# A change to a kernel

A Trainium2 kernel in Tile. Each change is traced through the code before it is run; then its result is given, and at the end why.

## The inputs

From the reference program:

~~~python
kernel_name = 'mk_adaln_ffn_d1_seqx_r2_033c92'
~~~

The reference program's inputs, by name, type and shape:

~~~text
x: float32 [32, 128, 2048]
condB_codebook: float32 [32]
L0_cond_weight: float32 [2048, 2048]
L0_cond_scale_log: float32 [2048, 16, 1]
L0_cond_lora_A: float32 [64, 2048]
L0_cond_lora_B: float32 [2048, 64]
L0_ffn_W_base: float32 [2048, 2048]
L0_ffn_b_base: float32 [2048]
L0_ffn_A_w: float32 [16, 2048]
L0_ffn_B_w: float32 [2048, 16]
L0_ffn_router_w: float32 [8, 2048]
L0_ffn_cores: float32 [8, 16, 16]
~~~

## The kernel

This version passes the check below.

~~~python
from contextlib import ExitStack
import concourse.bass as bass
import concourse.tile as tile
from concourse import mybir
from concourse.bass import ts
from concourse.masks import make_identity
from concourse._compat import with_exitstack
F32 = mybir.dt.float32
BF16 = mybir.dt.bfloat16
U16 = mybir.dt.uint16
I32 = mybir.dt.int32
AF = mybir.ActivationFunctionType
ALU = mybir.AluOpType
AX = mybir.AxisListType
PSUM = bass.MemoryType.PSUM
DRAM = bass.MemoryType.DRAM
P = 128
BIG = 3.0e38
LORA_SCALE = 32.0 / 64.0
MIX_SCALE = 32.0 / 16.0
def quantizer_tables(nc, work, const, psum, cb):
    K = cb.shape[1]
    T = K - 1
    levels = K.bit_length() - 1
    assert K == 1 << levels
    top = work.tile([P, 1], F32, name="top")
    nc.vector.tensor_reduce(top, cb, AX.X, ALU.max, apply_absolute_value=True)
    nc.vector.tensor_scalar(top, top, 1e-8, None, ALU.max)
    rtop = work.tile([P, 1], F32, name="rtop")
    nc.vector.reciprocal(rtop, top)
    nc.vector.tensor_scalar(cb, cb, rtop, None, ALU.mult)
    t = work.tile([P, T], F32, name="t")
    nc.vector.tensor_tensor(t, cb[:, 0:T], cb[:, 1:K], ALU.add)
    nc.vector.tensor_scalar(t, t, 0.5, None, ALU.mult)
    lo = work.tile([P, 1], F32, name="lo0")
    hi = work.tile([P, 1], F32, name="hi0")
    nc.vector.memset(lo, -BIG)
    nc.vector.memset(hi, BIG)
    for d in range(levels):
        n = 1 << d
        first, apart = (K >> (d + 1)) - 1, K >> d
        node = t[:, first : first + (n - 1) * apart + 1 : apart]
        lo2 = work.tile([P, n, 2], F32, name=f"lo{d + 1}")
        hi2 = work.tile([P, n, 2], F32, name=f"hi{d + 1}")
        nc.vector.tensor_copy(lo2[:, :, 0], lo)
        nc.vector.tensor_tensor(lo2[:, :, 1], lo, node, ALU.max)
        nc.vector.tensor_tensor(hi2[:, :, 0], hi, node, ALU.min)
        nc.vector.tensor_copy(hi2[:, :, 1], hi)
        lo, hi = (a.rearrange("p n c -> p (n c)") for a in (lo2, hi2))
    before = work.tile([P, T, T], F32, name="before")
    nc.gpsimd.memset(before, 0.0)
    for m in range(1, T):
        nc.gpsimd.memset(before[:, m, 0:m], 1.0)
    place = work.tile([P, T], F32, name="place")
    nc.vector.tensor_reduce(place, before, AX.X, ALU.add)
    def inner(a, n):
        return a.unsqueeze(1).to_broadcast([P, n, a.shape[1]])
    def outer(a, n):
        return a.unsqueeze(2).to_broadcast([P, a.shape[1], n])
    less = work.tile([P, T, T], F32, name="less")
    nc.vector.tensor_tensor(less, inner(t, T), outer(t, T), ALU.is_equal)
    nc.vector.tensor_tensor(before, before, less, ALU.mult)
    nc.vector.tensor_tensor(less, inner(t, T), outer(t, T), ALU.is_lt)
    nc.vector.tensor_tensor(less, less, before, ALU.add)
    rank = work.tile([P, T], F32, name="rank")
    nc.vector.tensor_reduce(rank, less, AX.X, ALU.add)
    nc.vector.tensor_tensor(less, inner(rank, T), outer(place, T), ALU.is_equal)
    nc.vector.tensor_tensor(less, less, inner(t, T), ALU.mult)
    tsort = work.tile([P, T], F32, name="tsort")
    nc.vector.tensor_reduce(tsort, less, AX.X, ALU.add)
    leaf = work.tile([P, T, K], F32, name="leaf")
    below = work.tile([P, T, K], F32, name="below")
    nc.vector.tensor_tensor(leaf, outer(tsort, K), inner(lo, T), ALU.is_ge)
    nc.vector.tensor_tensor(below, outer(tsort, K), inner(hi, T), ALU.is_lt)
    nc.vector.tensor_tensor(leaf, leaf, below, ALU.mult)
    nc.vector.tensor_tensor(leaf, leaf, inner(cb, T), ALU.mult)
    step = psum.tile([P, T], F32, name="step")
    nc.vector.tensor_reduce(step, leaf, AX.X, ALU.add)
    neg_t = const.tile([P, T], F32, name="neg_t")
    nc.vector.tensor_scalar(neg_t, tsort, -1.0, 0.0, ALU.mult, ALU.add)
    return neg_t, step
def exp_exact(nc, work, out, x):
    shape = list(x.shape)
    v = nc.vector
    v.tensor_scalar(x, x, -87.0, 88.0, ALU.max, ALU.min)
    k = work.tile(shape, F32, name="exp_k")
    half = 1.5 * 2.0**23
    v.tensor_scalar(k, x, 1.44269504088896341, half, ALU.mult, ALU.add)
    v.tensor_scalar(k, k, half, None, ALU.subtract)
    r = work.tile(shape, F32, name="exp_r")
    v.scalar_tensor_tensor(r, k, -0.693359375, x, ALU.mult, ALU.add)
    v.scalar_tensor_tensor(r, k, 2.12194440e-4, r, ALU.mult, ALU.add)
    y = work.tile(shape, F32, name="exp_y")
    v.tensor_scalar(y, r, 1.9875691500e-4, None, ALU.mult)
    for c in (1.3981999507e-3, 8.3334519073e-3, 4.1665795894e-2, 1.6666665459e-1, 5.0000001201e-1):
        v.scalar_tensor_tensor(y, y, c, r, ALU.add, ALU.mult)
    v.tensor_tensor(y, y, r, ALU.mult)
    v.tensor_tensor(y, y, r, ALU.add)
    bits = work.tile(shape, I32, name="exp_bits")
    v.tensor_scalar(bits, k, 127.0, float(1 << 23), ALU.add, ALU.mult)
    v.scalar_tensor_tensor(out, y, 1.0, bits.bitcast(F32), ALU.add, ALU.mult)
@with_exitstack
def adaln_ffn_kernel(
    ctx: ExitStack,
    tc: tile.TileContext,
    xT: bass.AP,
    codebook: bass.AP,
    weight: bass.AP,
    scale_log: bass.AP,
    lora_A: bass.AP,
    lora_B: bass.AP,
    lora_BT: bass.AP,
    wbT: bass.AP,
    bias: bass.AP,
    raT: bass.AP,
    bwT: bass.AP,
    cores: bass.AP,
    outT: bass.AP,
):
    nc = tc.nc
    D, N = xT.shape
    NS, _, NM, _ = weight.shape
    NB = wbT.shape[0]
    OQ = wbT.shape[3]
    O = NB * OQ
    BC = OQ // 4
    NOB = O // P
    NI = D // P
    R = lora_A.shape[0]
    NRA = raT.shape[2]
    Q = bwT.shape[0]
    E = NRA - Q
    K = codebook.shape[0]
    T = K - 1
    F = NM * P
    RP = 32
    TG = 1024
    HT = TG // 2
    QT = TG // 4
    NG = N // TG
    NSUB = TG // P
    OUTER = [1, 5, 6, 2, 3, 7, 4]
    INNER = [1, 6, 2, 5, 7, 3, 4]
    slot = {m: i for i, m in enumerate(OUTER)}
    place = {m: i for i, m in enumerate((1, 2, 4, 5, 6, 3, 7))}
    NK = NS // 4
    HB = NK * 2
    strip = [j * NK + k for k in range(NK) for j in range(4)]
    const = ctx.enter_context(tc.tile_pool(name="const", bufs=1))
    dram = ctx.enter_context(tc.tile_pool(name="dram", bufs=1, space=DRAM))
    rac = const.tile([P, NS, RP], F32, name="rac")
    nc.gpsimd.memset(rac, 0.0)
    cb = const.tile([P, K], F32, name="cb")
    ident = const.tile([P, P], F32, name="ident")
    ones = const.tile([P, 1], F32, name="ones")
    accs = [const.tile([P, HT], F32, name=f"accs_{h}") for h in range(2)]
    cores_sb = const.tile([P, 4, RP], F32, name="cores_sb")
    bw_sb = const.tile([P, NOB // 4, P], F32, name="bw_sb")
    def constants():
        make_identity(nc, ident)
        nc.gpsimd.memset(cores_sb, 0.0)
        nc.gpsimd.tensor_copy(ones, ident[:, Q : Q + 1])
        for j in range(1, 4):
            nc.gpsimd.tensor_tensor(ones, ones, ident[:, RP * j + Q : RP * j + Q + 1], ALU.add)
        for j in range(4):
            nc.sync.dma_start(cores_sb[:, j, 0:Q], cores)
            for rows, what in ((slice(RP * j, RP * j + Q), bwT), (slice(RP * j + Q, RP * j + Q + 1), bias)):
                nc.sync.dma_start(bw_sb[rows], what.rearrange("q (n j p) -> q j n p", j=4, p=P)[:, j])
    wc_dram = [dram.tile([P, 4, NB, 4, BC], F32, name=f"wc_dram{g}") for g in range(NK)]
    s_dram = dram.tile([7, 7, P, NK, OQ], F32, name="s_dram")
    UP = {1: 0, 2: 1, 7: 2, 4: 3}
    MORE = {5: 0, 6: 1, 3: 2}
    PAIRS = [(1, 2), (7, 4), (5, 6), (3,)]
    cols = {}
    def columns(g, b, up, more):
        cols[g, b] = {
            "up": up.rearrange("p (j b a c) -> p j b a c", j=4, b=2, a=2),
            "more": more.rearrange("p (j b a c) -> p j b a c", j=3, b=2, a=2),
        }
    def fetch(g, b):
        for j in range(4):
            ih, col = j // 2, j % 2
            nc.sync.dma_start(
                cols[g, b]["up"][:, ih::2, col],
                wc_dram[g][:, j, b].rearrange("p (h a) c -> p h a c", a=2),
            )
    def outer_w(v, g, b):
        up, more = cols[g, b]["up"], cols[g, b]["more"]
        def t(out, in0, in1, op):
            out, in0, in1 = (x.rearrange("p b a c -> p (b a c)") for x in (out, in0, in1))
            v.tensor_tensor(out, in0, in1, op)
        t(more[:, 0], up[:, 2], up[:, 3], ALU.add)
        t(more[:, 1], more[:, 0], up[:, 0], ALU.subtract)
        t(up[:, 2], up[:, 0], up[:, 2], ALU.subtract)
        t(more[:, 2], up[:, 1], more[:, 1], ALU.subtract)
    def inner_w(v, z, w11, w21, w12, w22):
        v.tensor_tensor(z[:, :, 0], w21, w22, ALU.add)
        v.tensor_tensor(z[:, :, 1], z[:, :, 0], w11, ALU.subtract)
        v.tensor_tensor(z[:, :, 3], w11, w21, ALU.subtract)
        v.tensor_tensor(z[:, :, 2], w12, z[:, :, 1], ALU.subtract)
    def some(g, b, ms):
        which, at = ("up", UP) if ms[0] in UP else ("more", MORE)
        return cols[g, b][which][:, at[ms[0]] : at[ms[0]] + len(ms)]
    def inner_some(v, g, b, ms, z):
        z = z.rearrange("p (o m c) -> p o m c", o=2, m=4)
        y = some(g, b, ms)
        inner_w(v, z[:, 0 : len(ms)], *(y[:, :, c, a] for c in range(2) for a in range(2)))
        cols[g, b][ms] = z
    def put(g, b, ms, q=nc.sync):
        c = ts(b, BC)
        y, z = some(g, b, ms), cols[g, b][ms]
        step = slot[ms[-1]] - slot[ms[0]] or 1
        to = s_dram[slot[ms[0]] : slot[ms[-1]] + 1 : step].rearrange("k m p g o -> p k m g o")
        for n in range(len(ms)):
            q.dma_start(to[:, n, 1:3, g, c], y[:, n, 1])
            q.dma_start(to[:, n, 3:7, g, c], z[:, n])
        q.dma_start(to[:, :, 0, g, c], y[:, :, 0, 0])
    with ExitStack() as sa:
        sa.enter_context(tc.manual_schedule())
        lap = sa.enter_context(tc.tile_pool(name="lap", bufs=4))
        big = sa.enter_context(tc.tile_pool(name="big", bufs=1))
        wcp = sa.enter_context(tc.tile_pool(name="wcp", bufs=3))
        wpool = sa.enter_context(tc.tile_pool(name="wpool", bufs=2))
        psum_t = sa.enter_context(tc.tile_pool(name="psum_t", bufs=1, space=PSUM))
        psum_d = sa.enter_context(tc.tile_pool(name="psum_d", bufs=1, space=PSUM))
        psum_m = sa.enter_context(tc.tile_pool(name="psum_m", bufs=3, space=PSUM))
        psum_a = sa.enter_context(tc.tile_pool(name="psum_a", bufs=2, space=PSUM))
        acc = [psum_a.tile([P, HT], F32, tag="acc", name=f"acc_{h}") for h in range(2)]
        ca = sa.enter_context(tc.tile_pool(name="ca", bufs=1))
        scale = ca.tile([P, NS, NM], F32, name="scale")
        rscale = ca.tile([P, NS, NM], F32, name="rscale")
        lora_BT_sb = ca.tile([2 * R, 2, 4, P], F32, name="lora_BT_sb")
        zp = sa.enter_context(tc.tile_pool(name="zp", bufs=2))
        strips = {}
        def load_w(i):
            w = wpool.tile([P, NM, P], F32, tag="w", name=f"w_{i}")
            nc.sync.dma_start(w, weight[strip[i]])
            strips.setdefault(i, {})["w"] = w
        def load_la(i):
            la = lap.tile([2 * R, P], F32, tag="la", name=f"la_{i}")
            for h in range(2):
                nc.sync.dma_start(la[h * R : h * R + R], lora_A[:, ts(strip[i], P)])
            strips.setdefault(i, {})["la"] = la
        with tc.tile_pool(name="tables", bufs=1) as tables:
            log = tables.tile([P, NS * NM], F32, name="log")
            nc.scalar.dma_start(log, scale_log.rearrange("p s m -> p (s m)"))
            for h in range(2):
                nc.scalar.dma_start(
                    lora_BT_sb[h * R : h * R + R], lora_BT.rearrange("r (f h n p) -> r h f n p", h=2, n=4, p=P)[:, h]
                )
            nc.sync.dma_start(cb, codebook.partition_broadcast(P))
            load_w(0)
            for i in range(3):
                load_la(i)
            load_w(1)
            exp_exact(nc, tables, scale.rearrange("p s m -> p (s m)"), log)
            nc.vector.reciprocal(rscale, scale)
            neg_t, step = quantizer_tables(nc, tables, const, psum_t, cb)
        mpool = sa.enter_context(tc.tile_pool(name="mpool", bufs=2))
        ypool = sa.enter_context(tc.tile_pool(name="ypool", bufs=1))
        apool = sa.enter_context(tc.tile_pool(name="apool", bufs=3))
        spool = sa.enter_context(tc.tile_pool(name="spool", bufs=2))
        xsp = sa.enter_context(tc.tile_pool(name="xsp", bufs=4))
        cl = sa.enter_context(tc.tile_pool(name="cl", bufs=1))
        lora_B_sb = zp.tile([P, NM, R], F32, tag="z", name="lora_B_sb")
        nc.sync.dma_start(lora_B_sb, lora_B.rearrange("(m p) r -> p m r", p=P))
        NST = NB // 2
        wb = []
        for b in range(NST):
            t = big.tile([P, NM, OQ], F32, name=f"wb_{b}")
            for h in range(2):
                m = ts(h, NM // 2)
                (nc.sync if h == 0 else nc.scalar).dma_start(t[:, m, :], wbT[b][:, m, :])
            wb.append(t)
        ra_sb = cl.tile([P, NM, NRA], F32, name="ra_sb")
        nc.sync.dma_start(ra_sb, raT)
        NC = 4
        CM = NM // NC
        stream = [(b, c) for c in range(NC) for b in range(NST, NB)]
        stream += [(b, c) for b in range(NST, NB) for c in range(NC)] * NS
        pieces = []
        def load_piece(q=nc.sync):
            if len(pieces) < len(stream):
                b, c = stream[len(pieces)]
                t = wcp.tile([P, CM, OQ], F32, tag="wbp", name=f"wbp_{len(pieces)}")
                q.dma_start(t, wbT[b][:, ts(c, CM), :])
                pieces.append(t)
        for _ in range(3):
            load_piece()
        taken = iter(range(len(stream)))
        def delta(i, f):
            d = psum_d.tile([P, NM // 2, P], F32, tag="d", name=f"d_{i}_{f}")
            for n in range(4):
                for h in range(2):
                    rows = slice(h * R, h * R + R)
                    nc.tensor.matmul(
                        d[:, 4 * h + n, :], lora_BT_sb[rows, f, n, :], strips[i]["la"][rows],
                        start=True, stop=True,
                    )
            strips[i]["d"] = d
        def half(i, f, t):
            return strips[i][t][:, ts(f, NM // 2), :]
        def new_a(i):
            strips[i]["a"] = apool.tile([P, NM, P], F32, tag="a", name=f"a_{i}")
        def scaled(i, f):
            if f == 0:
                new_a(i)
            nc.scalar.mul(half(i, f, "a"), strips[i]["d"], LORA_SCALE)
        def normalize(i, f):
            w = half(i, f, "w")
            if i == 0:
                nc.vector.scalar_tensor_tensor(w, strips[i]["d"], LORA_SCALE, w, ALU.mult, ALU.add)
            else:
                nc.gpsimd.tensor_tensor(w, w, half(i, f, "a"), ALU.add)
            r = rscale[:, strip[i], ts(f, NM // 2)]
            nc.gpsimd.tensor_tensor(w, w, r.unsqueeze(2).to_broadcast([P, NM // 2, P]), ALU.mult)
        def first_level(i):
            a = strips[i]["a"]
            nc.gpsimd.tensor_copy(a.rearrange("p m i -> p (m i)"), cb[:, 0:1].to_broadcast([P, F]))
        def quantize(i, at):
            q = strips[i]["w"].rearrange("p m i -> p (m i)")
            a = strips[i]["a"].rearrange("p m i -> p (m i)")
            for r in range(T):
                above = mpool.tile([P, F], BF16, tag="above", name=f"above_{i}_{r}")
                nc.scalar.activation(above, q, AF.Relu, bias=neg_t[:, r : r + 1])
                nc.vector.copy_predicated(
                    a, above.bitcast(U16), step[:, r : r + 1].to_broadcast([P, F])
                )
                for do in at.get(r, []):
                    do()
        def straight_through(i):
            for h in range(2):
                m = ts(h, NM // 2)
                w, a = strips[i]["w"][:, m, :], strips[i]["a"][:, m, :]
                sc = scale[:, strip[i], m].unsqueeze(2).to_broadcast([P, NM // 2, P])
                v = nc.vector if i == NS - 1 and h == 0 else nc.gpsimd
                v.tensor_tensor(a, a, w, ALU.subtract)
                v.tensor_tensor(a, a, w, ALU.add)
                v.tensor_tensor(a, a, sc, ALU.mult)
        lora_c = cl.tile([2 * R, NB // 2, OQ], F32, name="lora_c")
        lora_r = cl.tile([R, NRA], F32, name="lora_r")
        def lora_columns(pair):
            ps = psum_m.tile([P, OQ], F32, tag="m", name=f"lc_{pair}")
            for c in range(NC):
                bs = (2 * pair, 2 * pair + 1)
                t = [wb[b][:, ts(c, CM), :] if b < NST else pieces[next(taken)] for b in bs]
                for m in range(CM):
                    for h in range(2):
                        nc.tensor.matmul(
                            ps[h * R : h * R + R],
                            lora_B_sb[:, CM * c + m, :],
                            t[h][:, m, :],
                            start=c == 0 and m == 0,
                            stop=c == NC - 1 and m == CM - 1,
                            tile_position=(0, h * R),
                            skip_group_check=True,
                        )
                if bs[1] >= NST:
                    load_piece()
                    load_piece()
            nc.scalar.mul(lora_c[:, pair, :], ps, LORA_SCALE)
        def lora_router():
            ps = psum_m.tile([P, OQ], F32, tag="m", name="lc_r")
            for m in range(NM):
                nc.tensor.matmul(
                    ps[:R, :NRA], lora_B_sb[:, m, :], ra_sb[:, m, :], start=(m == 0), stop=(m == NM - 1)
                )
            nc.scalar.mul(lora_r, ps[:R, :NRA], LORA_SCALE)
        def low_rank(i, b, ps):
            rows = slice(b % 2 * R, b % 2 * R + R)
            nc.tensor.matmul(ps, strips[i]["la"][rows], lora_c[rows, b // 2, :], start=False, stop=True)
        def multiply(i, b, c):
            if c == 0:
                strips[i][b] = psum_m.tile([P, OQ], F32, tag="m", name=f"m_{i}_{b}")
            ps = strips[i][b]
            t = wb[b][:, ts(c, CM), :] if b < NST else pieces[next(taken)]
            for m in range(CM):
                nc.tensor.matmul(
                    ps, strips[i]["a"][:, CM * c + m, :], t[:, m, :], start=c == 0 and m == 0, stop=False
                )
            if c == NC - 1:
                low_rank(i, b, ps)
            if b >= NST:
                load_piece(nc.scalar if i == NS - 1 else nc.sync)
        def multiply_router(i):
            ps = psum_m.tile([P, OQ], F32, tag="m", name=f"m_{i}_r")
            for m in range(NM):
                nc.tensor.matmul(
                    ps[:, :NRA], strips[i]["a"][:, m, :], ra_sb[:, m, :], start=(m == 0), stop=False
                )
            nc.tensor.matmul(ps[:, :NRA], strips[i]["la"][:R], lora_r, start=False, stop=True)
            strips[i]["r"] = ps
        def keep(i, b):
            out = spool.tile([P, 4, BC], F32, tag="out", name=f"out_{i}_{b}")
            nc.scalar.copy(out.rearrange("p q c -> p (q c)"), strips[i][b])
            (nc.scalar if i == NS - 1 else nc.sync).dma_start(wc_dram[i // 4][:, i % 4, b], out)
        def keep_router(i):
            nc.scalar.copy(rac[:, strip[i], 0:NRA], strips[i]["r"][:, :NRA])
        def load_route(i):
            strips[i]["x"] = []
            for n in range(4):
                x = xsp.tile([P, 2 * HT], F32, tag="xs", name=f"xs_{i}_{n}")
                nc.sync.dma_start(x, xT[ts(strip[i], P), ts(n, 2 * HT)])
                strips[i]["x"].append(x)
        def route(i):
            for n in range(8):
                j = n % 4
                nc.tensor.matmul(
                    acc[n // 4][RP * j : RP * j + RP],
                    rac[:, strip[i], :],
                    strips[i]["x"][n // 2][:, ts(n % 2, HT)],
                    start=i == 0,
                    stop=i == NS - 1,
                    tile_position=(0, RP * j),
                    skip_group_check=True,
                )
        first = {}
        def first_fetch(h):
            g = NK - 1
            t = ypool.tile([P, 2048], F32, tag="up", name=f"first_{h}")
            z = ypool.tile([P, 1536], F32, tag="more", name=f"first_z_{h}")
            first[h] = (
                t[:, 0:1024].rearrange("p (b a k c) -> p b a k c", b=2, a=2, k=2),
                z[:, 0:1024].rearrange("p (o m c) -> p o m c", o=1, m=4),
            )
            for col in range(2):
                for a in range(2):
                    nc.sync.dma_start(first[h][0][:, col, a], wc_dram[g][:, col, ts(h, 2), a])
        def first_make(h):
            y, z = first[h]
            y = y.rearrange("p b a k c -> p b a (k c)")
            inner_w(nc.gpsimd, z, *(y[:, c : c + 1, a] for c in range(2) for a in range(2)))
        def first_put(h):
            y, z = first[h]
            y = y.rearrange("p b a k c -> p b a (k c)")
            c = ts(h, 2 * BC)
            to = s_dram[slot[1]].rearrange("m p g o -> p m g o")
            nc.sync.dma_start(to[:, 0, NK - 1, c], y[:, 0, 0])
            nc.sync.dma_start(to[:, 1:3, NK - 1, c], y[:, 1])
            nc.sync.dma_start(to[:, 3:7, NK - 1, c], z[:, 0])
        made = {5: [(0, 0)], 6: [(0, 1)], 7: [(0, 2)], 8: [(0, 3)], 9: [(1, 0)], 10: [(1, 1)],
                11: [(1, 2)], 12: [(1, 3)], 13: [(2, 0), (2, 1)], 14: [(2, 2), (2, 3)]}
        new_a(0)
        first_level(0)
        for f in range(2):
            delta(0, f)
            normalize(0, f)
        constants()
        for i in range(NS):
            at = {}
            def behind(r, f, *args):
                at.setdefault(r, []).append(lambda: f(*args))
            if i > 1:
                route(i - 2)
            if i + 1 < NS:
                delta(i + 1, 0)
                if i > 0:
                    behind(3, load_w, i + 1)
                behind(4, scaled, i + 1, 0)
                behind(8, normalize, i + 1, 0)
                behind(21, scaled, i + 1, 1)
                behind(23, normalize, i + 1, 1)
                behind(26, first_level, i + 1)
            if i > 1:
                behind(1, keep, i - 2, 1)
                behind(1, keep, i - 2, 3)
            if i > 0:
                behind(9, load_route, i - 1)
                for c in range(NC):
                    for b in (2, 0):
                        behind(2 + 3 * c, multiply, i - 1, b, c)
                behind(13, multiply_router, i - 1)
                if i + 1 < NS:
                    behind(13, delta, i + 1, 1)
                behind(16, keep, i - 1, 0)
                behind(17, keep, i - 1, 2)
                for c in range(NC):
                    for b in (3, 1):
                        behind((17, 19, 22, 25)[c], multiply, i - 1, b, c)
                behind(18, keep_router, i - 1)
                if i + 2 < NS:
                    behind(20, load_la, i + 2)
            else:
                behind(13, delta, i + 1, 1)
                behind(24, lora_columns, 0)
                behind(26, lora_columns, 1)
                behind(28, lora_router)
            for n, (g, b) in enumerate(made.get(i, [])):
                step_of = (10, 11, 14, 15, 17, 19, 22) if len(made[i]) == 1 else (
                    (4, 5, 8, 9, 10, 12, 14) if n == 0 else (17, 18, 21, 22, 24, 26, 29)
                )
                def begin(g, b):
                    columns(
                        g, b,
                        ypool.tile([P, 2048], F32, tag="up", name=f"up_{g}_{b}"),
                        ypool.tile([P, 1536], F32, tag="more", name=f"more_{g}_{b}"),
                    )
                    fetch(g, b)
                def inner_pair(g, b, ms):
                    z = zp.tile([P, 1024], F32, tag="z", name=f"z_{g}_{b}_{ms[0]}")
                    inner_some(nc.gpsimd, g, b, ms, z)
                behind(3 if len(made[i]) == 1 else 15 * n + 1, begin, g, b)
                r = step_of
                behind(r[0], outer_w, nc.gpsimd, g, b)
                behind(r[1], inner_pair, g, b, PAIRS[0])
                behind(r[1], inner_pair, g, b, PAIRS[1])
                behind(r[2], put, g, b, PAIRS[0])
                behind(r[3], put, g, b, PAIRS[1])
                behind(r[4], inner_pair, g, b, PAIRS[2])
                behind(r[4], inner_pair, g, b, PAIRS[3])
                behind(r[5], put, g, b, PAIRS[2])
                behind(r[6], put, g, b, PAIRS[3])
            if i == NS - 1:
                for h in range(2):
                    behind(9 * h + 2, first_fetch, h)
                    behind(9 * h + 6, first_make, h)
                    behind(9 * h + 9, first_put, h)
            quantize(i, at)
            straight_through(i)
        last = NS - 1
        route(last - 1)
        load_route(last)
        keep(last - 1, 1)
        keep(last - 1, 3)
        for bs in ((2, 0), (3, 1)):
            for c in range(NC):
                for b in bs:
                    multiply(last, b, c)
            if bs[0] == 2:
                multiply_router(last)
            for b in reversed(bs):
                keep(last, b)
            if bs[0] == 2:
                keep_router(last)
        route(last)
        for h in range(2):
            nc.scalar.copy(accs[h], acc[h])
    ctx.enter_context(tc.manual_schedule())
    def pool(name, bufs=1, **kwargs):
        return ctx.enter_context(tc.tile_pool(name=name, bufs=bufs, reuse_waits="tile", **kwargs))
    xpA = pool("xpA")
    mpU = pool("mpU")
    xp = pool("xp")
    tp = pool("tp")
    xrp = pool("xrp", 2)
    stp = pool("stp", 3)
    mp5 = pool("mp5")
    cp = pool("cp", 3)
    mpC = pool("mpC")
    mp1 = pool("mp1")
    up = pool("up")
    rp = pool("rp")
    ps_z = pool("ps_z", 3, space=PSUM)
    ps_m = pool("ps_m", 2, space=PSUM)
    home = {"M1": mp1, "M5": mp5, "U2": mpU, "C12": mpC}
    xTr = xT.rearrange("(c p) t -> p c t", p=P)
    outr = outT.rearrange("(c p) t -> p c t", p=P)
    state = {}
    live = {}
    def load_x(tag, g, ih, th):
        x = (xpA if tag == "xA" else xp).tile([P, HB, HT], F32, tag=tag, name=f"{tag}_{g}_{ih}{th}")
        for h in range(2):
            c = ts(h, HB // 2)
            nc.sync.dma_start(x[:, c], xTr[:, ts(2 * ih + h, HB // 2), ts(2 * g + th, HT)])
        live[tag] = x
    def load_s(n):
        k, m = OUTER[n // 7 % 7], INNER[n % 7]
        s = stp.tile([P, NK, OQ], F32, tag="s", name=f"s_{n}")
        nc.sync.dma_start(s, s_dram[slot[k], place[m]])
        state["s", n] = s
    def blk(x, a, b):
        return x[:, a * NK : (a + 1) * NK, b * QT : (b + 1) * QT]
    def outer(out, in0, in1, piece):
        c = ts(piece, HB // 4)
        nc.vector.tensor_tensor(live[out][:, c], live[in0][:, c], live[in1][:, c], ALU.subtract)
    OPERAND = {1: "xA", 5: "xB", 6: "xC", 2: "xA", 3: "xB", 7: "xA", 4: "xC"}
    def inner(n, t):
        x = live[OPERAND[OUTER[n % 7]]]
        out = tp.tile([P, NK, QT], F32, tag=f"t{t}", name=f"t{t}_{n}")
        state["t", n, t] = out
        in0, in1 = {
            1: lambda: (blk(x, 0, 1), blk(x, 0, 0)),
            2: lambda: (blk(x, 1, 1), state["t", n, 1]),
            3: lambda: (blk(x, 1, 1), blk(x, 0, 1)),
            4: lambda: (state["t", n, 2], blk(x, 1, 0)),
        }[t]()
        nc.vector.tensor_tensor(out, in0, in1, ALU.subtract)
    def product(n):
        o, m = n // 7, INNER[n % 7]
        x = live[OPERAND[OUTER[o % 7]]]
        rhs = {1: (0, 0), 2: (1, 0), 3: (1, 1)}.get(m)
        rhs = blk(x, *rhs) if rhs else state["t", o, {4: 4, 5: 1, 6: 2, 7: 3}[m]]
        s = state["s", n]
        more = m in (2, 3)
        key = {1: "a", 2: "a", 6: "b", 5: "c", 3: "c", 7: "d", 4: "e"}[m]
        if not more:
            state["z", o, key] = ps_z.tile([P, NK, QT], F32, tag="z", name=f"z_{n}")
        z = state["z", o, key]
        per = 512 // QT
        for c in range(NK):
            for k in range(NK):
                nc.tensor.matmul(
                    z[:, c, :],
                    s[:, k, ts(c, P)],
                    rhs[:, k, :],
                    start=not more and k == 0 and c % per == 0,
                    stop=k == NK - 1 and c % per == per - 1,
                    skip_group_check=True,
                )
    def bufs(g):
        return {t: state.get((t, g)) for t in ("M1", "M5", "U2", "C12")}
    def new(t, g):
        state[t, g] = home[t].tile([P, HB, HT], F32, tag=t, name=f"{t}_{g}")
        return state[t, g]
    def temp(t, o):
        state[t, o] = up.tile([P, NK, QT], F32, tag=t, name=f"{t}_{o}")
        return state[t, o]
    def block(g, o, a, b, ps, how):
        kind = OUTER[o % 7]
        add = ALU.subtract if kind == 4 else ALU.add
        t = {1: "M1", 5: "M5", 6: "U2", 2: "M1", 3: "C12", 7: "U2", 4: "U2"}[kind]
        dst = blk(state[t, g], a, b)
        if kind in (1, 5):
            nc.scalar.copy(dst, ps) if how is None else how(dst)
        elif kind == 6:
            m1 = blk(state["M1", g], a, b)
            if how is None:
                nc.vector.tensor_tensor(dst, ps, m1, ALU.add)
            else:
                how(dst)
                nc.gpsimd.tensor_tensor(dst, dst, m1, ALU.add)
        elif how is None:
            nc.vector.tensor_tensor(dst, dst, ps, add)
        else:
            c = cp.tile([P, NK, QT], F32, tag="c", name=f"c_{o}_{a}{b}")
            how(c)
            nc.gpsimd.tensor_tensor(dst, dst, c, add)
    def after(n):
        o, m = n // 7, INNER[n % 7]
        g = o // 7
        z = {k: state.get(("z", o, k)) for k in "abcde"}
        if m == 1:
            if OUTER[o % 7] in (1, 5, 6):
                new({1: "M1", 5: "M5", 6: "U2"}[OUTER[o % 7]], g)
            nc.scalar.copy(temp("m1", o), z["a"])
        elif m == 6:
            nc.vector.tensor_tensor(temp("u2", o), z["b"], state["m1", o], ALU.add)
        elif m == 2:
            block(g, o, 0, 0, z["a"], None)
        elif m == 5:
            nc.scalar.copy(temp("m5", o), z["c"])
        elif m == 7:
            nc.vector.tensor_tensor(temp("u3", o), z["d"], state["u2", o], ALU.add)
            block(
                g, o, 1, 1, None,
                lambda d: nc.gpsimd.tensor_tensor(d, state["u3", o], state["m5", o], ALU.add),
            )
        elif m == 3:
            block(
                g, o, 0, 1, None,
                lambda d: nc.vector.tensor_tensor(d, z["c"], state["u2", o], ALU.add),
            )
        elif m == 4:
            block(
                g, o, 1, 0, None,
                lambda d: nc.vector.tensor_tensor(d, state["u3", o], z["e"], ALU.subtract),
            )
    def join(t, g, parts):
        u = state["U2", g]
        m5 = state["M5", g]
        out = new("C12", g) if t == "C12" else m5
        for a in range(2):
            for b in range(2):
                nc.gpsimd.tensor_tensor(blk(out, a, b), blk(u, a, b), blk(m5, a, b), ALU.add)
    def logits(g):
        ps = ps_m.tile([P, 4, P], F32, tag="m", name=f"ra_{g}")
        for n in range(4):
            nc.tensor.matmul(ps[:, n], accs[g // 2][:, ts(n, P)], ident, start=True, stop=True)
        state["ra", g] = ps
    def softmax(g):
        ra = rp.tile([P, NSUB, NRA], F32, tag="ra", name=f"ra_sb_{g}")
        for h in range(2):
            c = RP * (2 * (g % 2) + h)
            nc.vector.tensor_copy(ra[:, 4 * h : 4 * h + 4, :], state["ra", g][:, :, c : c + NRA])
        lg = ra[:, :, Q:NRA]
        stat = rp.tile([P, NSUB], F32, tag="stat", name=f"stat_{g}")
        nc.vector.tensor_reduce(stat, lg, AX.X, ALU.max)
        e = rp.tile([P, NSUB, E], F32, tag="e", name=f"e_{g}")
        nc.vector.tensor_tensor(e, lg, stat.unsqueeze(2).to_broadcast([P, NSUB, E]), ALU.subtract)
        nc.scalar.activation(e, e, AF.Exp)
        total = rp.tile([P, NSUB], F32, tag="total", name=f"total_{g}")
        nc.vector.tensor_reduce(total, e, AX.X, ALU.add)
        nc.vector.reciprocal(total, total)
        nc.vector.tensor_tensor(e, e, total.unsqueeze(2).to_broadcast([P, NSUB, E]), ALU.mult)
        z = rp.tile([P, NSUB, E, Q], F32, tag="zt", name=f"zt_{g}")
        for j in range(NSUB):
            nc.vector.tensor_tensor(
                z[:, j],
                e[:, j, :].unsqueeze(2).to_broadcast([P, E, Q]),
                ra[:, j, 0:Q].unsqueeze(1).to_broadcast([P, E, Q]),
                ALU.mult,
            )
        state["zt", g] = z.rearrange("p j e r -> p j (e r)")
    def flip(g, h):
        z = state["zt", g]
        ps = ps_m.tile([P, HT], F32, tag="m", name=f"zt_ps_{g}_{h}")
        for j in range(4):
            nc.tensor.transpose(ps[:, ts(j, P)], z[:, 4 * h + j, :], ident)
        nc.scalar.copy(z[:, 4 * h : 4 * h + 4, :].rearrange("p j c -> p (j c)"), ps)
    def mix(g, h):
        if h == 0:
            state["mx", g] = rp.tile([P, TG], F32, tag="mx", name=f"mx_{g}")
        ps = ps_m.tile([P, HT], F32, tag="m", name=f"mx_ps_{g}_{h}")
        zt = state["zt", g][:, 4 * h : 4 * h + 4, :].rearrange("p j c -> p (j c)")
        nc.tensor.matmul(ps, cores_sb.rearrange("p g q -> p (g q)"), zt, start=True, stop=True)
        nc.scalar.activation(
            state["mx", g][:, ts(h, HT)], ps, AF.Identity, bias=ones, scale=MIX_SCALE
        )
    def rest(t, g, ph, th, pair):
        out = state[t, g]
        c = slice(2 * pair, 2 * pair + 2)
        for d in range(2):
            ob = HB * ph + 2 * pair + d
            j = ob % 4
            ps = ps_m.tile([P, HT], F32, tag="m", name=f"r_{t}_{g}_{pair}{d}")
            nc.tensor.matmul(
                ps,
                bw_sb[RP * j : RP * j + Q + 1, ob // 4, :],
                state["mx", g][RP * j : RP * j + Q + 1, ts(th, HT)],
                start=True,
                stop=True,
            )
            state["r", d] = ps
        for d in range(2):
            o = out[:, 2 * pair + d, :]
            nc.vector.tensor_tensor(o, o, state["r", d], ALU.add)
        nc.gpsimd.tensor_tensor(out[:, c], out[:, c], state["xr", t, pair], ALU.add)
    def load_r(t, g, ph, th, pair):
        xr = xrp.tile([P, 2, HT], F32, tag="xr", name=f"xr_{t}_{g}_{pair}")
        nc.sync.dma_start(xr, xTr[:, HB * ph + 2 * pair : HB * ph + 2 * pair + 2, ts(2 * g + th, HT)])
        state["xr", t, pair] = xr
    def store(t, g, ph, th, pair):
        c = HB * ph + 2 * pair
        nc.sync.dma_start(outr[:, c : c + 2, ts(2 * g + th, HT)], state[t, g][:, 2 * pair : 2 * pair + 2])
    early, late = {}, {}
    def at(where, n, f, *args):
        where.setdefault(n, []).append((f, args))
    at(early, 1, lambda g: load_x("xC", g, 1, 1))
    at(early, 8, lambda g: load_x("xA", g, 1, 0))
    at(early, 15, lambda g: load_x("xB", g, 1, 1))
    at(early, 29, lambda g: load_x("xA", g, 0, 1))
    at(early, 43, lambda g: g + 1 < NG and (load_x("xA", g + 1, 0, 0), load_x("xB", g + 1, 0, 1)))
    for i in range(4):
        at(late, 1 + i, lambda g, i: outer("xB", "xB", "xA", i), i)
        at(late, 8 + i, lambda g, i: outer("xC", "xC", "xB", i), i)
        at(late, 22 + i, lambda g, i: outer("xC", "xC", "xA", i), i)
        at(late, 30 + i, lambda g, i: outer("xA", "xB", "xA", i), i)
    at(late, 12, logits)
    at(late, 12, softmax)
    at(late, 15, lambda g: (flip(g, 0), flip(g, 1)))
    at(late, 17, lambda g: (mix(g, 0), mix(g, 1)))
    at(late, 22, lambda g: join("C12", g, None))
    at(late, 43, lambda g: join("C22", g, None))
    for t, n, ph, th in (("M1", 29, 0, 0), ("C12", 36, 0, 1), ("M5", 44, 1, 1), ("U2", 50, 1, 0)):
        for pair in range(4):
            at(late, n + pair - 1, lambda g, *a: load_r(a[0], g, *a[1:]), t, ph, th, pair)
            at(late, n + pair, lambda g, *a: rest(a[0], g, *a[1:]), t, ph, th, pair)
            at(late, n + pair + 2, lambda g, *a: store(a[0], g, *a[1:]), t, ph, th, pair)
    def last_fetch(b, t):
        buf = home[t].tile([P, 4096], F32, tag=t, name=f"last_{b}")
        columns(NK - 1, b, buf[:, 0:2048], buf[:, 2048:3584])
        fetch(NK - 1, b)
    def last_make(b, q):
        v, g = nc.vector, NK - 1
        outer_w(v, g, b)
        for pair in (((5, 6), (2, 7)), ((3,), (4,))):
            for ms in pair:
                inner_some(v, g, b, ms, cp.tile([P, 1024], F32, tag="c", name=f"lz_{b}_{ms[0]}"))
            for ms in pair:
                put(g, b, ms, q)
    NP = 49
    total = NP * NG
    for n in range(3):
        load_s(n)
    load_x("xA", 0, 0, 0)
    last_fetch(0, "U2")
    last_fetch(2, "M5")
    last_make(0, nc.sync)
    last_make(2, nc.sync)
    load_x("xB", 0, 0, 1)
    last_fetch(1, "C12")
    last_fetch(3, "U2")
    for t in (1, 2):
        inner(0, t)
    begun = {
        0: [lambda: last_make(1, nc.gpsimd)],
        1: [lambda: last_make(3, nc.gpsimd)],
    }
    def do(where, n):
        for g in range(NG):
            for f, args in where.get(n - NP * g, []):
                f(g, *args)
    for n in range(total + 8):
        do(early, n)
        o, j = n // 7, n % 7
        if n < total:
            product(n)
        do(late, n)
        for f in begun.get(n, []):
            f()
        if o < total // 7:
            if j == 0:
                inner(o, 3)
            if j == 2:
                inner(o, 4)
            if j in (5, 6) and o + 1 < total // 7:
                inner(o + 1, j - 4)
        if n + 3 < total and n < total:
            load_s(n + 3)
        if 1 <= n <= total:
            after(n - 1)
def _layouts(
    x, condB_codebook, L0_cond_weight, L0_cond_scale_log, L0_cond_lora_A, L0_cond_lora_B,
    L0_ffn_W_base, L0_ffn_b_base, L0_ffn_A_w, L0_ffn_B_w, L0_ffn_router_w, L0_ffn_cores,
):
    import numpy as np
    a = {k: np.asarray(v) for k, v in locals().items() if k != "np"}
    O, D = a["L0_cond_weight"].shape
    nm, ns, nb = O // P, D // P, 4
    ra = np.concatenate([a["L0_ffn_A_w"], a["L0_ffn_router_w"]], axis=0)
    return {
        "xT": a["x"].reshape(-1, D).T,
        "codebook": a["condB_codebook"],
        "weight": a["L0_cond_weight"].reshape(nm, P, ns, P).transpose(2, 1, 0, 3),
        "scale_log": a["L0_cond_scale_log"].reshape(nm, P, ns).transpose(1, 2, 0),
        "lora_A": a["L0_cond_lora_A"],
        "lora_B": a["L0_cond_lora_B"],
        "lora_BT": a["L0_cond_lora_B"].T,
        "wbT": a["L0_ffn_W_base"].T.reshape(nm, P, 4, nb, -1).transpose(3, 1, 0, 2, 4).reshape(nb, P, nm, -1),
        "bias": a["L0_ffn_b_base"].reshape(1, -1),
        "raT": ra.T.reshape(nm, P, -1).transpose(1, 0, 2),
        "bwT": a["L0_ffn_B_w"].T,
        "cores": a["L0_ffn_cores"].reshape(-1, a["L0_ffn_cores"].shape[2]),
    }
def kernel(**inputs):
    import numpy as np
    import concourse.bacc as bacc
    from concourse.bass_utils import run_bass_kernel_spmd
    shape = np.asarray(inputs["x"]).shape
    nc = bacc.Bacc("TRN2", target_bir_lowering=False, num_devices=1)
    arrays, args = {}, []
    for name, v in _layouts(**inputs).items():
        v = np.ascontiguousarray(v)
        arrays[f"in_{name}"] = v
        args.append(
            nc.dram_tensor(f"in_{name}", v.shape, mybir.dt.from_np(v.dtype), kind="ExternalInput").ap()
        )
    n, d = shape[0] * shape[1], shape[2]
    args.append(nc.dram_tensor("outT", (d, n), F32, kind="ExternalOutput").ap())
    with tile.TileContext(nc) as tc:
        adaln_ffn_kernel(tc, *args)
    r = run_bass_kernel_spmd(nc, [arrays], core_ids=[0])
    return np.ascontiguousarray(r.results[0]["outT"].T).reshape(shape)
~~~

## The check

Each version is built for the chip and then run in the instruction-level simulator with its race detector on. The run must end, and the outputs must be finite and agree with the reference within bounds. A version can fail by a data race, a semaphore race, a deadlock, NaN or inf, wrong values, a read of memory that it has not written, or a refusal by the build. The simulator fills memory that was never written with NaN and refuses most reads of bytes that still belong to an earlier tile. Tile gives a tile its slot at its first write; tiles of one tag take their slots in the order in which the code first writes them, while other ready work may be reordered; a deadlock over slots is found when the kernel is built.

## Change 1, to the kernel above

~~~diff
--- before.py
+++ after.py
@@ -78,7 +78,12 @@
     nc.vector.tensor_reduce(step, leaf, AX.X, ALU.add)
     neg_t = const.tile([P, T], F32, name="neg_t")
     nc.vector.tensor_scalar(neg_t, tsort, -1.0, 0.0, ALU.mult, ALU.add)
-    return neg_t, step
+    base = const.tile([P, 3], F32, name="base")
+    nc.vector.tensor_tensor(base[:, 0:1], step[:, 0:1], cb[:, 0:1], ALU.subtract)
+    nc.vector.tensor_copy(base[:, 2:3], step[:, 0:1])
+    nc.vector.tensor_tensor(base[:, 1:2], step[:, 1:2], base[:, 2:3], ALU.subtract)
+    nc.vector.tensor_copy(base[:, 2:3], tsort[:, 1:2])
+    return neg_t, step, base
 def exp_exact(nc, work, out, x):
     shape = list(x.shape)
     v = nc.vector
@@ -255,8 +260,9 @@
             load_w(1)
             exp_exact(nc, tables, scale.rearrange("p s m -> p (s m)"), log)
             nc.vector.reciprocal(rscale, scale)
-            neg_t, step = quantizer_tables(nc, tables, const, psum_t, cb)
+            neg_t, step, base = quantizer_tables(nc, tables, const, psum_t, cb)
         mpool = sa.enter_context(tc.tile_pool(name="mpool", bufs=2))
+        mpool0 = sa.enter_context(tc.tile_pool(name="mpool0", bufs=1))
         ypool = sa.enter_context(tc.tile_pool(name="ypool", bufs=1))
         apool = sa.enter_context(tc.tile_pool(name="apool", bufs=3))
         spool = sa.enter_context(tc.tile_pool(name="spool", bufs=2))
@@ -276,8 +282,7 @@
         nc.sync.dma_start(ra_sb, raT)
         NC = 4
         CM = NM // NC
-        stream = [(b, c) for c in range(NC) for b in range(NST, NB)]
-        stream += [(b, c) for b in range(NST, NB) for c in range(NC)] * NS
+        stream = [(b, c) for b in range(NST, NB) for c in range(NC)] * (NS + 1)
         pieces = []
         def load_piece(q=nc.sync):
             if len(pieces) < len(stream):
@@ -314,19 +319,33 @@
                 nc.gpsimd.tensor_tensor(w, w, half(i, f, "a"), ALU.add)
             r = rscale[:, strip[i], ts(f, NM // 2)]
             nc.gpsimd.tensor_tensor(w, w, r.unsqueeze(2).to_broadcast([P, NM // 2, P]), ALU.mult)
-        def first_level(i):
-            a = strips[i]["a"]
-            nc.gpsimd.tensor_copy(a.rearrange("p m i -> p (m i)"), cb[:, 0:1].to_broadcast([P, F]))
+        def level_0(i, f, part):
+            q, a = half(i, f, "w"), half(i, f, "a")
+            if part == 0:
+                strips[i]["sg"] = mpool0.tile([P, NM // 2, P], BF16, tag="sg", name=f"sg_{i}_{f}")
+                nc.scalar.activation(strips[i]["sg"], q, AF.Relu, bias=neg_t[:, 0:1])
+            sg = strips[i]["sg"]
+            if part == 1:
+                nc.scalar.activation(sg, sg, AF.Sign)
+            if part == 2:
+                nc.scalar.activation(a, sg, AF.Identity, bias=cb[:, 0:1], scale=base[:, 0:1])
+        def level_1(i, f):
+            lv = mpool0.tile([P, NM // 2, P], F32, tag="lv", name=f"lv_{i}_{f}")
+            strips[i]["lv"] = lv
+            nc.gpsimd.tensor_scalar(lv, half(i, f, "w"), base[:, 2:3], base[:, 1:2], ALU.is_gt, ALU.mult)
+        def both_levels(i, f):
+            a = half(i, f, "a")
+            nc.gpsimd.tensor_tensor(a, a, strips[i]["lv"], ALU.add)
         def quantize(i, at):
             q = strips[i]["w"].rearrange("p m i -> p (m i)")
             a = strips[i]["a"].rearrange("p m i -> p (m i)")
-            for r in range(T):
+            for r in range(2, T):
                 above = mpool.tile([P, F], BF16, tag="above", name=f"above_{i}_{r}")
                 nc.scalar.activation(above, q, AF.Relu, bias=neg_t[:, r : r + 1])
                 nc.vector.copy_predicated(
                     a, above.bitcast(U16), step[:, r : r + 1].to_broadcast([P, F])
                 )
-                for do in at.get(r, []):
+                for do in at.get(r - 2, []):
                     do()
         def straight_through(i):
             for h in range(2):
@@ -342,8 +361,7 @@
         def lora_columns(pair):
             ps = psum_m.tile([P, OQ], F32, tag="m", name=f"lc_{pair}")
             for c in range(NC):
-                bs = (2 * pair, 2 * pair + 1)
-                t = [wb[b][:, ts(c, CM), :] if b < NST else pieces[next(taken)] for b in bs]
+                t = [wb[pair][:, ts(c, CM), :], pieces[next(taken)]]
                 for m in range(CM):
                     for h in range(2):
                         nc.tensor.matmul(
@@ -355,9 +373,7 @@
                             tile_position=(0, h * R),
                             skip_group_check=True,
                         )
-                if bs[1] >= NST:
-                    load_piece()
-                    load_piece()
+                load_piece()
             nc.scalar.mul(lora_c[:, pair, :], ps, LORA_SCALE)
         def lora_router():
             ps = psum_m.tile([P, OQ], F32, tag="m", name="lc_r")
@@ -366,9 +382,13 @@
                     ps[:R, :NRA], lora_B_sb[:, m, :], ra_sb[:, m, :], start=(m == 0), stop=(m == NM - 1)
                 )
             nc.scalar.mul(lora_r, ps[:R, :NRA], LORA_SCALE)
-        def low_rank(i, b, ps):
-            rows = slice(b % 2 * R, b % 2 * R + R)
-            nc.tensor.matmul(ps, strips[i]["la"][rows], lora_c[rows, b // 2, :], start=False, stop=True)
+        def low_rank(i, bs):
+            for b in bs:
+                rows = slice(b // NST * R, b // NST * R + R)
+                nc.tensor.matmul(
+                    strips[i][b], strips[i]["la"][rows], lora_c[rows, b % NST, :],
+                    start=False, stop=True,
+                )
         def multiply(i, b, c):
             if c == 0:
                 strips[i][b] = psum_m.tile([P, OQ], F32, tag="m", name=f"m_{i}_{b}")
@@ -378,8 +398,6 @@
                 nc.tensor.matmul(
                     ps, strips[i]["a"][:, CM * c + m, :], t[:, m, :], start=c == 0 and m == 0, stop=False
                 )
-            if c == NC - 1:
-                low_rank(i, b, ps)
             if b >= NST:
                 load_piece(nc.scalar if i == NS - 1 else nc.sync)
         def multiply_router(i):
@@ -439,56 +457,67 @@
             nc.sync.dma_start(to[:, 1:3, NK - 1, c], y[:, 1])
             nc.sync.dma_start(to[:, 3:7, NK - 1, c], z[:, 0])
         made = {5: [(0, 0)], 6: [(0, 1)], 7: [(0, 2)], 8: [(0, 3)], 9: [(1, 0)], 10: [(1, 1)],
-                11: [(1, 2)], 12: [(1, 3)], 13: [(2, 0), (2, 1)], 14: [(2, 2), (2, 3)]}
+                11: [(1, 2)], 12: [(1, 3)], 13: [(2, 0)], 14: [(2, 1)], 15: [(2, 2), (2, 3)]}
+        def products(i, bs, c):
+            for b in bs:
+                multiply(i, b, c)
+            if c == NC - 1:
+                low_rank(i, bs)
         new_a(0)
-        first_level(0)
         for f in range(2):
             delta(0, f)
             normalize(0, f)
+            for part in range(3):
+                level_0(0, f, part)
+            level_1(0, f)
+            both_levels(0, f)
         constants()
         for i in range(NS):
             at = {}
             def behind(r, f, *args):
                 at.setdefault(r, []).append(lambda: f(*args))
             if i > 1:
+                products(i - 2, (3, 1), NC - 1)
                 route(i - 2)
+                behind(5, keep, i - 2, 3)
+                behind(6, keep, i - 2, 1)
             if i + 1 < NS:
                 delta(i + 1, 0)
                 if i > 0:
                     behind(3, load_w, i + 1)
-                behind(4, scaled, i + 1, 0)
+                behind(7, scaled, i + 1, 0)
                 behind(8, normalize, i + 1, 0)
-                behind(21, scaled, i + 1, 1)
-                behind(23, normalize, i + 1, 1)
-                behind(26, first_level, i + 1)
-            if i > 1:
-                behind(1, keep, i - 2, 1)
-                behind(1, keep, i - 2, 3)
+                for f, (a, b, c, d, e) in enumerate(((10, 12, 14, 12, 15), (16, 19, 21, 17, 22))):
+                    behind(a, level_0, i + 1, f, 0)
+                    behind(b, level_0, i + 1, f, 1)
+                    behind(c, level_0, i + 1, f, 2)
+                    behind(d, level_1, i + 1, f)
+                    behind(e, both_levels, i + 1, f)
+                behind(13, scaled, i + 1, 1)
+                behind(14, normalize, i + 1, 1)
             if i > 0:
                 behind(9, load_route, i - 1)
-                for c in range(NC):
-                    for b in (2, 0):
-                        behind(2 + 3 * c, multiply, i - 1, b, c)
+                for c in range(2):
+                    behind(2 + 3 * c, products, i - 1, (2, 0), c)
+                if i + 1 < NS:
+                    behind(5, delta, i + 1, 1)
+                for c in range(2, NC):
+                    behind(2 + 3 * c, products, i - 1, (2, 0), c)
                 behind(13, multiply_router, i - 1)
-                if i + 1 < NS:
-                    behind(13, delta, i + 1, 1)
-                behind(16, keep, i - 1, 0)
                 behind(17, keep, i - 1, 2)
-                for c in range(NC):
-                    for b in (3, 1):
-                        behind((17, 19, 22, 25)[c], multiply, i - 1, b, c)
-                behind(18, keep_router, i - 1)
+                behind(18, keep, i - 1, 0)
+                for c in range(NC - 1):
+                    behind((17, 20, 23)[c], products, i - 1, (3, 1), c)
+                behind(22, keep_router, i - 1)
                 if i + 2 < NS:
                     behind(20, load_la, i + 2)
             else:
-                behind(13, delta, i + 1, 1)
-                behind(24, lora_columns, 0)
-                behind(26, lora_columns, 1)
-                behind(28, lora_router)
+                behind(5, delta, i + 1, 1)
+                behind(22, lora_columns, 0)
+                behind(24, lora_columns, 1)
+                behind(26, lora_router)
             for n, (g, b) in enumerate(made.get(i, [])):
-                step_of = (10, 11, 14, 15, 17, 19, 22) if len(made[i]) == 1 else (
-                    (4, 5, 8, 9, 10, 12, 14) if n == 0 else (17, 18, 21, 22, 24, 26, 29)
-                )
+                step_of = (9, 10, 13, 14, 17, 20, 22) if n == 0 else (20, 22, 24, 25, 26, 27, 28)
                 def begin(g, b):
                     columns(
                         g, b,
@@ -499,7 +528,7 @@
                 def inner_pair(g, b, ms):
                     z = zp.tile([P, 1024], F32, tag="z", name=f"z_{g}_{b}_{ms[0]}")
                     inner_some(nc.gpsimd, g, b, ms, z)
-                behind(3 if len(made[i]) == 1 else 15 * n + 1, begin, g, b)
+                behind((3, 17)[n], begin, g, b)
                 r = step_of
                 behind(r[0], outer_w, nc.gpsimd, g, b)
                 behind(r[1], inner_pair, g, b, PAIRS[0])
@@ -512,23 +541,23 @@
                 behind(r[6], put, g, b, PAIRS[3])
             if i == NS - 1:
                 for h in range(2):
-                    behind(9 * h + 2, first_fetch, h)
-                    behind(9 * h + 6, first_make, h)
-                    behind(9 * h + 9, first_put, h)
+                    behind(9 * h + 7, first_fetch, h)
+                    behind(9 * h + 11, first_make, h)
+                    behind(9 * h + 14, first_put, h)
             quantize(i, at)
             straight_through(i)
         last = NS - 1
+        products(last - 1, (3, 1), NC - 1)
         route(last - 1)
         load_route(last)
+        keep(last - 1, 3)
         keep(last - 1, 1)
-        keep(last - 1, 3)
         for bs in ((2, 0), (3, 1)):
             for c in range(NC):
-                for b in bs:
-                    multiply(last, b, c)
+                products(last, bs, c)
             if bs[0] == 2:
                 multiply_router(last)
-            for b in reversed(bs):
+            for b in bs:
                 keep(last, b)
             if bs[0] == 2:
                 keep_router(last)
~~~

### Trace

1. The hunks, in order.
 - `quantizer_tables`: new const tile `base` [P,3], made from `step` (PSUM), `cb` and `tsort`.
 - Caller: unpacks `base`; new pool `mpool0`, bufs=1, with tags `sg` (BF16) and `lv` (F32).
 - `stream`: reordered to b-major, repeated NS+1 times.
 - `first_level` goes; `level_0`, `level_1` and `both_levels` come; `quantize` starts at r=2 and looks up `at.get(r - 2)`.
 - `lora_columns`, `low_rank`: block pairs become (pair, pair+2); `low_rank` moves out of `multiply`.
 - `made`: last group spread over i = 13, 14, 15; `products` added; startup and loop keys moved.
 - `step_of`, `begin` keys, `first_*` keys (tags `up`, `more` of `ypool`, bufs=1), and the tail.

2. Sizes. `up` is [P,2048], viewed as j=4, b=2, a=2, c, so BC=128 and OQ=512. `product` runs `s[:, k, ts(c, P)]` for c in range(NK) over 512 columns, so NK=4. `strip` has 4·NK=16 entries and is indexed by i below NS, so NS=16 and NS−1=15. `made` covers groups 0 to 2 and `first_*` takes group 3, which agrees. Step keys up to 29 in the earlier code with `range(T)` fit K=32, T=31. The new lookup then covers keys 0 to 28, and the largest new key is 28. No callback is dropped.

3. Is `base` legal and written before use? Column 0 is step[0]−cb[0]: one PSUM input, one SBUF input on Vector. Column 2 holds step[0] for a moment, column 1 becomes step[1]−step[0], then column 2 becomes `tsort[:, 1:2]`. Tile orders these reads and writes. `level_1` gives (q > t1)·(step1−step0). `level_0` gives sign(relu(q−t0))·(step0−cb0)+cb0. Their sum is cb0, step0 or step1 up to rounding. GpSimd sees only SBUF here (`lv`, `w`, `base`, `a`), so the Trainium skill's PSUM ban for that engine is kept.

4. Is `a` allocated at startup? `new_a(0)` remains ahead of the loop and `level_0` part 2 writes each half. For i+1, `scaled` f=0 at key 7 calls `new_a`; `normalize` at 8 reads that half before `level_0` part 2 overwrites it at 14. Half 1: 13, 14, then 21. `sg` has one slot: half 0 uses 10, 12, 14; half 1 begins at 16. `lv`: 12, 15, then 17, 22. No overlap in either tag.

5. Do the pieces match the stream? `lora_columns(0)` takes block 2, c=0..3; `lora_columns(1)` takes block 3. Afterwards `multiply` for (2,0) takes only block 2's pieces, then (3,1) block 3's. Each consumption loads one piece. Strip i−2's final piece, c=3 of block 3, is taken at the top of iteration i, ahead of the next strip's block 2. The order holds, and NS+1=17 rounds match one LoRA pass plus 16 strips.

6. Does `low_rank` index its rows correctly? Block b uses row half b//2 and column index b%2. `lora_columns(pair)` puts `wb[pair]` in half 0 and block pair+2 in half 1. They agree.

7. Can PSUM tag `m`, three slots, lock? In iteration i, `m_{i-1}_2` and `m_{i-1}_0` first appear at key 2, while `keep(i-2,3)` and `keep(i-2,1)` are at 5 and 6. The TensorE write must await a ScalarE copy that is later in the code. Before that copy, ScalarE has only Relu steps, which need Vector and no new product. The matmuls being copied stand earlier on TensorE. No cycle follows across those two engines from the printed lines.

8. Is each W block kept before its fetch? Group 2's last strip, 11, has b=2 and b=0 kept at i=12, keys 17 and 18, and b=3 and b=1 at i=13, keys 5 and 6. (2,0) is fetched at i=13 key 3, (2,1) at i=14, the rest at i=15. For `first_fetch`, strip 13's blocks 3 and 1 are kept at i=15 keys 5 and 6, ahead of keys 7 and 16. The data order is right.

9. Now `ypool` at i=15, one slot for `up`, one for `more`. `made[15]` is [(2,2),(2,3)]. For n=0:
 - key 3: `begin` creates `up_2_2`, and `fetch` writes it by sync DMAs;
 - key 9: `outer_w` reads and writes it on GpSimd, first writing `more_2_2`;
 - key 10: `inner_pair` reads it;
 - keys 13 and 14: `put` of PAIRS[0] and PAIRS[1] read it through `nc.sync`.
 The same iteration satisfies `if i == NS - 1`: `behind(9 * h + 7, first_fetch, h)` gives key 7 for h=0. That function takes `tag="up"` and its first write is `nc.sync.dma_start(first[h][0][:, col, a], ...)`.

10. Does `first_0` have a slot at key 7? The sole `up` slot belongs to `up_2_2` until all its accessors finish, among them `outer_w` at 9 and the sync puts at 13 and 14. The `first_0` DMA is issued on the sync queue before those puts. It cannot go until the puts are done, and the puts stand behind it on the same in-order sync issue stream, under `tc.manual_schedule()`. That is a cycle. First writes of one tag follow code order, so `first_0` cannot be put after `up_2_3` at key 17 either.

11. Could the old layout have had the same overlap? There `made` ended at 14, and i=15 held only `first_*`; at i=13 the second `begin` (key 16) followed the first block's last put (key 14). The overlap is new. The (2,2)/(2,3) pair is spaced with care: `up_2_2` is last read at 14 and `up_2_3` begins at 17. The `first_*` tiles at 7 and 16 cut into both.

12. Weighing: the quantizer, stream, low-rank and DRAM order close. The `up` slot cycle at i=15 involves no timing, so it is met on every schedule, when slots are assigned at build. Forecast: a deadlock over the `ypool` slot, with `first_0` waiting for `up_2_2`.

Verdict before the run: it deadlocks (chance of passing: 4 in 100).

### Result

The version deadlocked.

~~~text
DeadlockException: Deadlock detected!
Tile first_0_4924 (needed by I-4926, InstDMACopy from kernel.py::446) is waiting for a slot of tag 'up' of pool 'ypool' (bufs=1); all of that tag's slots are held by up_2_2_4890.
If the tiles on a line above must be live at the same time, raise bufs= for their tag or give some of them another tag.
  line 889, in kernel: with tile.TileContext(nc) as tc:
~~~

## Trying a fix

Steps 9 and 10 found this fault. The message's up_2_2_4890 holds ypool's single `up` slot (bufs=1), and I-4926 is the key-7 fetch of first_0_4924. The `made` entry for i=15 must go, so group 2 finishes by i=14, before `first_fetch`.

~~~diff
--- before.py
+++ after.py
@@ -458,5 +458,5 @@
             nc.sync.dma_start(to[:, 3:7, NK - 1, c], z[:, 0])
         made = {5: [(0, 0)], 6: [(0, 1)], 7: [(0, 2)], 8: [(0, 3)], 9: [(1, 0)], 10: [(1, 1)],
-                11: [(1, 2)], 12: [(1, 3)], 13: [(2, 0)], 14: [(2, 1)], 15: [(2, 2), (2, 3)]}
+                11: [(1, 2)], 12: [(1, 3)], 13: [(2, 0), (2, 1)], 14: [(2, 2), (2, 3)]}
         def products(i, bs, c):
             for b in bs:
~~~

At i=14 the last `up` put is at key 25 and the last `more` put at 28, before `first_0` at i=15. Block (2, 1) is fetched at i=13 key 17, after strip 11's keep at key 6. The risk is `more`: the second `outer_w` at key 20 waits for the first block's sync put at 22. That put needs only GpSimd work from key 17 and earlier, so no cycle appears. No tile is added; a hidden later fault remains possible. Chance of passing: 86 in 100.

The patched version gave wrong values.

~~~text
output 0 (32, 128, 2048): relative error 9.634e-02 (under 2e-2 is asked for); farthest at (2, 83, 1152): 0.7962504625320435 for 1.3422715663909912
~~~

### A second try, on top of the first

The slot deadlock is gone, and a second fault that it hid now shows: relative error 9.634e-02 against 2e-2. `delta` stores its tile under one entry, `strips[i]["d"]`. Each iteration calls `delta(i + 1, 0)` at its top. The change then runs `delta` for half 1 at key 5, in both branches, but `scaled(i + 1, 0)` only at key 7. By then the entry names `d_{i+1}_1`, so half 0 of `a`, and through `normalize` half 0 of `w`, receives half 1's LoRA product; `d_{i+1}_0` is never read. Strips 1 to 15 are affected; strip 0 normalizes after each delta. Before the change the keys were 4 and 13. A repair must read half 0 before key 5. Returning `scaled` to key 4 does so for both branches and keeps the early second delta.

~~~diff
--- before.py
+++ after.py
@@ -486,5 +486,5 @@
                 if i > 0:
                     behind(3, load_w, i + 1)
-                behind(7, scaled, i + 1, 0)
+                behind(4, scaled, i + 1, 0)
                 behind(8, normalize, i + 1, 0)
                 for f, (a, b, c, d, e) in enumerate(((10, 12, 14, 12, 15), (16, 19, 21, 17, 22))):
~~~

Half 0 now reads `d_{i+1}_0` at key 4, and half 1 reads its own tile at 13. The single `d` slot is free once the ScalarE read ends, so the delta at 5 can follow. `new_a` moves to key 4, but `a_{i-2}` has its last matmuls at the iteration's top, so three `a` slots suffice. `normalize` at 8 still follows. The block pairing and piece order recount correctly; another value fault remains the risk. Chance of passing: 93 in 100.

The patched version passed the check.

The run confirms both patches together; the patched version was not run on a chip, and the first patch alone still failed. They cure both faults, giving up the spread of group 2 into i=15 and `scaled` at key 7. "must go" is too strong: later `first_*` keys with one block at 15 could also avoid the cycle. "must read half 0 before key 5" likewise: the delta could move. "needs only GpSimd work" omits key 20's `load_piece`, ahead on sync.

## Why change 1 failed

The message names the held slot, and the keys give the first rule: with one slot per tag, a tile's first write waits for the last access of the tile that holds the slot. If that access stands later on the same in-order queue, as here, or waits for that write through other queues, the wait never ends. In the kernel before the change, `made` ended at 14, which kept `up` and `more` clear for the `first_*` calls in iteration `NS - 1`.

The second rule concerns Python names. A callback looks up `strips[i]["d"]` when it runs, and Tile orders accesses to the tile that it finds there. Nothing ties the entry to the half that is meant. In the earlier code, `scaled` for half 0 ran before `delta` for half 1 rebound the entry, and that order was its only protection.

On a chip. The build stops while the instructions are being ordered, so no program exists and nothing reaches a chip.

The trace in hindsight. Steps 9 and 10 decided the build's result. Step 11's spacing of the (2,2)/(2,3) pair holds for `up` only: `outer_w` of (2,3) first writes `more_2_3` at key 20, before the last put of `more_2_2` at 22. The patched version keeps those keys at i=13 and 14 and passes, since that put waits for no GpSimd work behind the `outer_w`. Step 2 inferred K, NK and NS from loops and keys. The output's last size in the second message, 2048, is D and bears out NS=16 and NK=4.

The trace missed the second fault. Step 4 lists `scaled` at key 7 without the `delta` at key 5 that rebinds the entry it reads, and step 12 calls the quantizer closed without checking which half of the LoRA product reaches it. The first try left the fault in place, and its run gave wrong values. Step 7's doubt over tag `m` is settled by the patched version, which keeps those keys and passes.

To carry over. When blocks move between iterations that share a one-slot tag, list every first write and last access by key, including the special-case users of the last iteration. When a callback's key moves, also check which Python entry it rebinds before a later callback reads it.
